# A change to a kernel

A Trainium2 kernel in raw Bass. Each change is traced through the code before it is run; then its result is given, and at the end why.

## The inputs

From the reference program:

~~~python
kernel_name = 'mk_flamingo_gated_d1_seqx_r8_e96fe5'
~~~

The reference program's inputs, by name, type and shape:

~~~text
x: float32 [16, 64, 512]
ctx_1024: float32 [16, 64, 128]
g_xattn: float32 [1]
g_ffn: float32 [1]
L0_xattn_Wq: float32 [64, 64]
L0_xattn_Wk: float32 [64, 64]
L0_xattn_Wv: float32 [64, 64]
L0_xattn_Wskip: float32 [64, 64]
L0_ffn_c1_w: float32 [16, 512]
L0_ffn_c2_w: float32 [1792, 16]
L0_ffn_w1: float32 [1792, 512]
L0_ffn_w2t: float32 [1792, 512]
~~~

## The kernel

This version passes the check below. Parts that the changes do not touch are left out, as marked.

~~~python
import concourse.bass as bass
from concourse import mybir
from contextlib import ExitStack
def flamingo_gated_layer(
    nc: bass.Bass,
    x: bass.AP,
    ctx: bass.AP,
    g_xattn: bass.AP,
    g_ffn: bass.AP,
    Wq: bass.AP,
    Wk: bass.AP,
    Wv: bass.AP,
    Wskip: bass.AP,
    c1_w: bass.AP,
    c2_w: bass.AP,
    w1: bass.AP,
    w2t: bass.AP,
    out: bass.AP,
):
# ... lines 20 to 25 left out
    P = 128
    B, C, N = x.shape
    M = ctx.shape[2]
    R = c1_w.shape[0]
    F = w1.shape[0]
    BLK = 32
    TILES = B * C // P
    PAIR = P // C
    ND = N // P
    NF = F // P
    GF = 4
    GROUPS = [(g, min(GF, NF - g)) for g in range(0, NF, GF)]
    NG = len(GROUPS)
# ... lines 39 to 44 stand in the diff
    w1_rows = w1.rearrange("(k p) n -> p k n", p=P)
    w2_rows = w2t.rearrange("(k p) n -> p k n", p=P)
    c2_rows = c2_w.rearrange("(k p) r -> p k r", p=P)
    stack = ExitStack()
    with stack:
        def sb(name, shape, dt=f32):
            return stack.enter_context(nc.sbuf_tensor(name, shape, dt))
        def bank(name):
            return stack.enter_context(nc.psum_tensor(name, [P, 512], f32))
        def sem(name):
            return stack.enter_context(nc.semaphore(name))
        w1T_hi = sb("w1T_hi", [P, ND, F], f32r)
        w1T_lo = sb("w1T_lo", [P, ND, F], f32r)
# ... lines 58 to 65 stand in the diff
        WT_lo = sb("WT_lo", [P, 2, P], f32r)
        ident = sb("ident", [P, P])
# ... lines 68 to 92 stand in the diff
        probs = sb("probs", [P, ND, PAIR, M])
        PT_hi = sb("PT_hi", [P, PAIR, N], f32r)
        PT_lo = sb("PT_lo", [P, PAIR, N], f32r)
        stats2 = sb("stats2", [P, 6])
        mv2 = sb("mv2", [P, 2])
        rstd2 = sb("rstd2", [P, 1])
        xf = sb("xf", [P, N])
        xfT_hi = sb("xfT_hi", [P, ND, P], f32r)
        xfT_lo = sb("xfT_lo", [P, ND, P], f32r)
        t_parts = sb("t_parts", [P, P], f32r)
        blk_max = sb("blk_max", [P, GW // BLK])
        is_max = sb("is_max", [P, GW], bf16)
        first = sb("first", [P, 2, GW], bf16)
        h = sb("h", [P, 2, GW])
# ... lines 107 to 113 stand in the diff
        ffn_ps = bank("ffn")
        att_ps = [bank("att0"), bank("att1")]
        s_x = [sem("x0_in"), sem("xrest_in")]
# ... lines 117 to 124 stand in the diff
        consts_ready = sem("consts_ready")
        tanh_ready = sem("tanh_ready")
        wprod_ready = sem("wprod_ready")
        whi_ready = sem("whi_ready")
        wlo_ready = sem("wlo_ready")
# ... lines 130 to 137 stand in the diff
        c2_top_ready = sem("c2_top_ready")
        c2_parts_ready = sem("c2_parts_ready")
# ... lines 140 to 147 stand in the diff
        up_lo_ready = sem("up_lo_ready")
        ctx_hi_ready = sem("ctx_hi_ready")
        ctx_lo_ready = sem("ctx_lo_ready")
        AV_done = sem("AV_done")
        AV_hi_ready = sem("AV_hi_ready")
        AV_lo_ready = sem("AV_lo_ready")
# ... lines 154 to 161 left out
        xattn_done = sem("xattn_done")
# ... lines 163 to 165 left out
        var1_ready = sem("var1_ready")
# ... lines 167 to 173 left out
        t_hi_ready = sem("t_hi_ready")
        t_ready = sem("t_ready")
# ... lines 176 to 182 left out
        hT_hi_ready = sem("hT_hi_ready")
        hT_lo_ready = sem("hT_lo_ready")
        ffn_done = sem("ffn_done")
        out_ready = sem("out_ready")
# ... lines 187 to 194 stand in the diff
            return buf[:, bass.ds(t, 1), :].rearrange("p o w -> p (o w)")
        def three_passes(ps, lhs_hi, lhs_lo, rhs_hi, rhs_lo, start=True, stop=True):
            nc.tensor.matmul(ps, lhs_hi, rhs_hi, start=start, stop=False)
            nc.tensor.matmul(ps, lhs_hi, rhs_lo, start=False, stop=False)
            return nc.tensor.matmul(ps, lhs_lo, rhs_hi, start=False, stop=stop)
        block = stack.enter_context(nc.Block())
# ... lines 201 to 229 stand in the diff
            sp.wait_ge(s_out, 16 * TILES)
        @block.gpsimd
        def _(pool):
            nc.gpsimd.memset(W_bd[:], 0.0).then_inc(zeroed, 1)
# ... lines 234 to 250 stand in the diff
                pool.wait_ge(var2_ready, t + 1)
                nc.gpsimd.tensor_tensor(rstd2[:], rstd2[:], minus_half[:], ALU.pow).then_inc(rstd2_ready, 1)
            def up_low(t):
                pool.wait_ge(up_hi_ready, t + 1)
                nc.gpsimd.tensor_tensor(up_lo[:], up[:], up_hi[:].bitcast(f32), ALU.subtract).then_inc(up_lo_ready, 1)
            def normalise(t):
                for half in range(2):
                    pool.wait_ge(inv_sum_ready, t * 2 + half + 1)
                    js = slice(half * ND // 2, (half + 1) * ND // 2)
                    cols = slice(half * ND * PAIR // 2, (half + 1) * ND * PAIR // 2)
# ... lines 261 to 280 stand in the diff
                rstd2_step(t)
        @block.scalar
        def _(act):
            act.dma_start(c2_raw[:], c2_rows).then_inc(s_c, 16)
            for r in range(REP):
# ... lines 286 to 306 stand in the diff
                    for jj in range(ND // 2):
                        for b in range(PAIR):
                            j = half * ND // 2 + jj
                            col = j * PAIR + b
                            at = (jj * PAIR + b) * M
                            last = nc.scalar.activation(probs[:, j, b, :], att_ps[half][:, at:at + M], ACT.Exp,
                                                        bias=neg_max[:, col:col + 1],
                                                        accum_out=row_sum[:, col:col + 1])
                    last.then_inc(exp_ready, 1)
            def PT_high(t):
                for b in range(PAIR):
                    act.wait_ge(probs_turned, t * 2 + b + 1)
                    nc.scalar.activation(PT_hi[:, b, :], att_ps[b][:], ACT.Copy).then_inc(PT_hi_ready, 1)
            def xfT_high(t):
                act.wait_ge(xf_turned, t + 1)
# ... lines 322 to 366 stand in the diff
        @block.vector
        def _(dve):
# ... lines 369 to 396 stand in the diff
                    w = ND * PAIR // 2
                    nc.vector.tensor_reduce(neg_max[:, half * w:(half + 1) * w],
                                            att_ps[half][:].rearrange("p (k m) -> p k m", m=M), AX.X, ALU.max,
                                            negate=True).then_inc(neg_max_ready, 1)
            def inv_sums(t):
                for half in range(2):
                    w = ND * PAIR // 2
                    dve.wait_ge(exp_ready, t * 2 + half + 1)
                    nc.vector.reciprocal(inv_sum[:, half * w:(half + 1) * w], row_sum[:, half * w:(half + 1) * w]
                                         ).then_inc(inv_sum_ready, 1)
            def PT_low(t):
                for b in range(PAIR):
                    dve.wait_ge(PT_hi_ready, t * 2 + b + 1)
                    nc.vector.tensor_tensor(PT_lo[:, b, :], att_ps[b][:], PT_hi[:, b, :].bitcast(f32), ALU.subtract
                                            ).then_inc(PT_lo_ready, 1)
            def x2_step(t):
# ... lines 413 to 422 stand in the diff
                dve.wait_ge(rstd2_ready, t + 1)
                nc.vector.tensor_scalar(xf[:], at_tile(rows, t), mv2[:, 0:1], rstd2[:], ALU.subtract, ALU.mult).then_inc(xf_ready, 1)
            def xfT_low(t):
# ... lines 426 to 436 stand in the diff
                blocks = inter_ps[g % 2][:, 0:w].rearrange("p (b i) -> p b i", i=BLK)
                nc.vector.tensor_reduce(blk_max[:, 0:w // BLK], blocks, AX.X, ALU.max).then_inc(blk_max_ready, 1)
                dve.wait_ge(blk_max_ready, n + 1)
# ... lines 440 to 445 stand in the diff
            def mask(t, g):
                w = GROUPS[g][1] * P
                n = t * NG + g
                dve.wait_ge(H_done, n + 1)
                dve.wait_ge(first_ready, n + 1)
                nc.vector.scalar_tensor_tensor(h[:, g % 2, 0:w], first[:, g % 2, 0:w], 1.0, H_ps[g % 2][:, 0:w],
                                               ALU.is_equal, ALU.mult).then_inc(h_ready, 1)
            def hT_low(t, g):
                w = GROUPS[g][1] * P
                dve.wait_ge(hT_hi_ready, t * NG + g + 1)
                nc.vector.scalar_tensor_tensor(hT_lo[:, g % 2, 0:w], turn_ps[:, 0:w], 0.0, hT_hi[:, g % 2, 0:w].bitcast(f32),
                                               ALU.max, ALU.subtract).then_inc(hT_lo_ready, 1)
            def result(t):
# ... lines 459 to 524 stand in the diff
            choose(t, 0)
            choose(t, 1)
            for g in range(NG):
                mask(t, g)
                hT_low(t, g)
                if g + 2 < NG:
                    choose(t, g + 2)
            result(t)
        @block.tensor
        def _(pe):
# ... lines 535 to 553 stand in the diff
                for b in range(PAIR):
                    for j in range(ND):
                        last = nc.tensor.transpose(att_ps[b][:, j * P:(j + 1) * P], probs[:, j, b, :], ident[:])
                    last.then_inc(probs_turned, 1)
            def xattn(t):
                pe.wait_ge(PT_lo_ready, t * 2 + 1)
# ... lines 560 to 566 stand in the diff
                pe.wait_ge(xf_ready, t + 1)
                for d in range(ND):
                    last = nc.tensor.transpose(H_ps[0][:, d * P:(d + 1) * P], xf[:, d * P:(d + 1) * P], ident[:])
                last.then_inc(xf_turned, 1)
# ... lines 571 to 579 stand in the diff
                if g == 0:
                    pe.wait_ge(t_ready, t + 1)
                if g >= 2:
                    pe.wait_ge(is_max_ready, t * NG + g - 1)
                nc.tensor.matmul(inter_ps[g % 2][:, 0:n * P], t_parts[:], c2T[:, k0 * P:(k0 + n) * P],
                                 start=True, stop=True).then_inc(inter_done, 1)
            def H(t, g):
                k0, n = GROUPS[g]
                fs = slice(k0 * P, (k0 + n) * P)
                if g >= 2:
                    pe.wait_ge(h_ready, t * NG + g - 1)
                for d in range(ND):
                    last = three_passes(H_ps[g % 2][:, 0:n * P], xfT_hi[:, d, :], xfT_lo[:, d, :], w1T_hi[:, d, fs], w1T_lo[:, d, fs],
                                        d == 0, d == ND - 1)
                last.then_inc(H_done, 1)
            def turn_h(t, g):
                pe.wait_ge(h_ready, t * NG + g + 1)
                if g >= 1:
                    pe.wait_ge(hT_lo_ready, t * NG + g)
                for k in range(GROUPS[g][1]):
                    ks = slice(k * P, (k + 1) * P)
                    last = nc.tensor.transpose(turn_ps[:, ks], h[:, g % 2, ks], ident[:])
                last.then_inc(h_turned, 1)
# ... lines 603 to 631 stand in the diff
                for k in range(n):
                    last = nc.tensor.transpose(inter_ps[g % 2][:, k * P:(k + 1) * P],
# ... lines 634 to 678 stand in the diff
            inter(t, 0)
            inter(t, 1)
            H(t, 0)
            H(t, 1)
            for g in range(NG):
                turn_h(t, g)
                if g + 2 < NG:
                    inter(t, g + 2)
                    H(t, g + 2)
                down(t, g)
_INS = ['x', 'ctx_1024', 'g_xattn', 'g_ffn', 'L0_xattn_Wq', 'L0_xattn_Wk', 'L0_xattn_Wv', 'L0_xattn_Wskip',
# ... lines 690 to 705 left out
~~~

## The check

Each version is built for the chip and then run in the instruction-level simulator with its race detector on. The run must end, and the outputs must be finite and agree with the reference within bounds. A version can fail by a data race, a semaphore race, a deadlock, NaN or inf, wrong values, a read of memory that it has not written, or a refusal by the build. The simulator fills memory that was never written with NaN and refuses most reads of bytes that still belong to an earlier tile.

## Change 1, to the kernel above

~~~diff
--- before.py
+++ after.py
@@ -39,6 +39,8 @@
     GW = GF * P
     EPS = 1e-5
     REP = P // R
+    W1_SLOTS = TILES - 1
+    W2_SLOTS = 4
     x_rows = x.rearrange("(t b) c n -> (b c) t n", b=PAIR)
     out_rows = out.rearrange("(t b) c n -> (b c) t n", b=PAIR)
     ctx_rows = ctx.rearrange("(t b) c m -> (b c) t m", b=PAIR)
@@ -58,8 +60,7 @@
         w2_hi = sb("w2_hi", [P, NF, N], f32r)
         w2_lo = sb("w2_lo", [P, NF, N], f32r)
         c2T = sb("c2T", [P, F], f32r)
-        c1T_hi = sb("c1T_hi", [P, ND * P], f32r)
-        c1T_lo = sb("c1T_lo", [P, ND * P], f32r)
+        c1T_parts = sb("c1T_parts", [P, ND, 2, P // 2], f32r)
         G_hi = sb("G_hi", [P, P], f32r)
         G_lo = sb("G_lo", [P, P], f32r)
         WT_hi = sb("WT_hi", [P, 2, P], f32r)
@@ -68,25 +69,31 @@
         doubling = sb("doubling", [P, GW], bf16)
         minus_half = sb("minus_half", [P, 1])
         eps = sb("eps", [P, 1])
+        over_n = sb("over_n", [P, 1])
+        minus_over_n = sb("minus_over_n", [P, 1])
         gates = sb("gates", [P, 2])
         tanh_g = sb("tanh_g", [P, 2])
+        W_in = sb("W_in", [P, 4, C])
         W_bd = sb("W_bd", [P, 4, P])
         c2_raw = sb("c2_raw", [P, NF, R])
-        c2_top = sb("c2_top", [P, NF, R], f32r)
-        c2_parts = sb("c2_parts", [P, NF + 1, 4, R])
-        w2_stage = sb("w2_stage", [P, 2, N])
+        w2_stage = sb("w2_stage", [P, W2_SLOTS, N])
         rows = sb("rows", [P, TILES, N])
-        stats1 = sb("stats1", [P, 6])
-        mv1 = sb("mv1", [P, 2])
+        x_sum = sb("x_sum", [P, 1])
+        neg_mean = sb("neg_mean", [P, 1])
+        square_sum = sb("square_sum", [P, 1])
+        var_eps = sb("var_eps", [P, 1])
         rstd1 = sb("rstd1", [P, 1])
+        centred = sb("centred", [P, N])
         up = sb("up", [P, N])
         up_hi = sb("up_hi", [P, N], f32r)
         up_lo = sb("up_lo", [P, N], f32r)
         ctx_all = sb("ctx_all", [P, TILES, M])
-        ctx_hi = sb("ctx_hi", [P, PAIR * M], f32r)
-        ctx_lo = sb("ctx_lo", [P, PAIR * M], f32r)
-        AV_hi = sb("AV_hi", [P, 4, P], f32r)
-        AV_lo = sb("AV_lo", [P, 4, P], f32r)
+        ctx_hi = sb("ctx_hi", [P, M], f32r)
+        ctx_lo = sb("ctx_lo", [P, M], f32r)
+        A_hi = sb("A_hi", [P, PAIR * M], f32r)
+        A_lo = sb("A_lo", [P, PAIR * M], f32r)
+        v_hi = sb("v_hi", [P, 2 * PAIR, C], f32r)
+        v_lo = sb("v_lo", [P, 2 * PAIR, C], f32r)
         neg_max = sb("neg_max", [P, ND * PAIR])
         row_sum = sb("row_sum", [P, ND * PAIR])
         inv_sum = sb("inv_sum", [P, ND * PAIR])
@@ -107,7 +114,7 @@
         hT_hi = sb("hT_hi", [P, 2, GW], f32r)
         hT_lo = sb("hT_lo", [P, 2, GW], f32r)
         c1_rep = xf
-        w1_stage = h
+        c2_parts = h[:].rearrange("p a b -> p (a b)")[:, 0:(NF + 1) * 4 * R].rearrange("p (k a r) -> p k a r", a=4, r=R)
         inter_ps = [bank("inter0"), bank("inter1")]
         H_ps = [bank("H0"), bank("H1")]
         turn_ps = bank("turn")
@@ -117,8 +124,8 @@
         s_small = sem("small_in")
         s_c = sem("c_in")
         s_ctx = sem("ctx_in")
-        s_w1 = [sem("w1_even_in"), sem("w1_odd_in")]
-        s_w2 = [sem("w2_even_in"), sem("w2_odd_in")]
+        s_w1 = [sem(f"w1_slot{n}_in") for n in range(W1_SLOTS)]
+        s_w2 = [sem(f"w2_slot{n}_in") for n in range(W2_SLOTS)]
         s_out = sem("out_written")
         zeroed = sem("zeroed")
         ident_ready = sem("ident_ready")
@@ -130,8 +137,10 @@
         w1_turned = sem("w1_turned")
         w1_hi_ready = sem("w1_hi_ready")
         w1_lo_ready = sem("w1_lo_ready")
+        W_bd_ready = sem("W_bd_ready")
         w2_hi_ready = sem("w2_hi_ready")
-        w2_lo_ready = sem("w2_lo_ready")
+        w2_lo_even_ready = sem("w2_lo_even_ready")
+        w2_lo_odd_ready = sem("w2_lo_odd_ready")
         c1_turned = sem("c1_turned")
         c1_hi_ready = sem("c1_hi_ready")
         c1_lo_ready = sem("c1_lo_ready")
@@ -140,8 +149,10 @@
         c2_turned = sem("c2_turned")
         c2_ready = sem("c2_ready")
         consts2_ready = sem("consts2_ready")
-        stats1_ready = sem("stats1_ready")
-        mv1_ready = sem("mv1_ready")
+        x_sum_ready = sem("x_sum_ready")
+        neg_mean_ready = sem("neg_mean_ready")
+        centred_ready = sem("centred_ready")
+        square_sum_ready = sem("square_sum_ready")
         rstd1_ready = sem("rstd1_ready")
         up_ready = sem("up_ready")
         up_hi_ready = sem("up_hi_ready")
@@ -187,8 +198,11 @@
         def wait_past(eng, semaphore, n):
             if not isinstance(n, int) or n > 0:
                 eng.wait_ge(semaphore, n)
+        CONSTS = 9
         def flat(buf):
             return buf[:].rearrange("p a b -> p (a b)")
+        def flat2(ap):
+            return ap.rearrange("p a b -> p (a b)")
         def chunks(ps):
             return ps[:].rearrange("p (d f) -> p d f", d=ND)
         def at_tile(buf, t):
@@ -201,29 +215,24 @@
         @block.sync
         def _(sp):
             sp.dma_start(rows[:, 0, :], x_rows[:, 0, :]).then_inc(s_x[0], 16)
-            sp.wait_ge(zeroed, 1)
             for n, w in enumerate((Wk, Wq, Wv, Wskip)):
                 for b in range(PAIR):
-                    sp.dma_start(W_bd[b * C:(b + 1) * C, n, b * C:(b + 1) * C], w).then_inc(s_small, 16)
+                    sp.dma_start(W_in[b * C:(b + 1) * C, n, :], w).then_inc(s_small, 16)
             sp.dma_start(ctx_all[:], ctx_rows).then_inc(s_ctx, 16)
-            def load_w1(k, slot):
-                sp.dma_start(w1_stage[:, slot, :], w1_rows[:, bass.ds(k, 1), :].rearrange("p o n -> p (o n)")
-                             ).then_inc(s_w1[slot], 16)
-            def load_w2(k, slot):
-                sp.dma_start(w2_stage[:, slot, :], w2_rows[:, bass.ds(k, 1), :].rearrange("p o n -> p (o n)")
-                             ).then_inc(s_w2[slot], 16)
-            for slot in range(2):
-                load_w1(slot, slot)
-            for slot in range(2):
-                load_w2(slot, slot)
-            sp.dma_start(rows[:, 1:, :], x_rows[:, 1:, :]).then_inc(s_x[1], 16)
-            with sp.Fori(1, NF // 2) as i:
-                for slot in range(2):
-                    sp.wait_ge(w1_turned, i * 2 + slot - 1)
-                    load_w1(i * 2 + slot, slot)
-                for slot in range(2):
-                    sp.wait_ge(w2_lo_ready, i * 2 + slot - 1)
-                    load_w2(i * 2 + slot, slot)
+            for k in range(NF):
+                slot = k % W1_SLOTS
+                if k >= W1_SLOTS:
+                    sp.wait_ge(w1_turned, k - W1_SLOTS + 1)
+                sp.dma_start(rows[:, 1 + slot, :], w1_rows[:, k, :]).then_inc(s_w1[slot], 16)
+            for k in range(NF):
+                slot = k % W2_SLOTS
+                if k >= W2_SLOTS:
+                    sp.wait_ge(w2_lo_odd_ready if k % 2 else w2_lo_even_ready, (k - W2_SLOTS) // 2 + 1)
+                sp.dma_start(w2_stage[:, slot, :], w2_rows[:, k, :]).then_inc(s_w2[slot], 16)
+                if k == 7:
+                    sp.wait_ge(w1_turned, NF)
+                    sp.dma_start(rows[:, 1, :], x_rows[:, 1, :]).then_inc(s_x[1], 16)
+            sp.dma_start(rows[:, 2:, :], x_rows[:, 2:, :]).then_inc(s_x[1], 16)
             with sp.Fori(0, TILES) as t:
                 sp.wait_ge(out_ready, t + 1)
                 sp.dma_start(out_rows[:, bass.ds(t, 1), :], rows[:, bass.ds(t, 1), :]).then_inc(s_out, 16)
@@ -234,17 +243,27 @@
             nc.gpsimd.memset(ident[:], 0.0).then_inc(zeroed, 1)
             nc.gpsimd.memset(minus_half[:], -0.5).then_inc(consts_ready, 1)
             nc.gpsimd.memset(eps[:], EPS).then_inc(consts_ready, 1)
-            nc.gpsimd.memset(ctx_hi[:].bitcast(f32), 0.0).then_inc(consts_ready, 1)
-            nc.gpsimd.memset(ctx_lo[:].bitcast(f32), 0.0).then_inc(consts_ready, 1)
+            nc.gpsimd.memset(over_n[:], 1.0 / N).then_inc(consts_ready, 1)
+            nc.gpsimd.memset(minus_over_n[:], -1.0 / N).then_inc(consts_ready, 1)
             nc.gpsimd.memset(c2_parts[:, NF, :, :], 0.0).then_inc(consts_ready, 1)
+            for buf in (A_hi[:], A_lo[:], v_hi[:], v_lo[:]):
+                nc.gpsimd.memset(buf.bitcast(f32), 0.0).then_inc(consts_ready, 1)
             pool.wait_ge(zeroed, 2)
             nc.gpsimd.affine_select(out=ident[:], in_=ident[:], compare_op=ALU.not_equal, fill=1.0, base=0,
                                     pattern=[[-1, P]], channel_multiplier=1).then_inc(ident_ready, 1)
+            def mean1(t):
+                pool.wait_ge(x_sum_ready, t + 1)
+                nc.gpsimd.tensor_tensor(neg_mean[:], x_sum[:], minus_over_n[:], ALU.mult).then_inc(neg_mean_ready, 1)
             def rstd1_step(t):
-                pool.wait_ge(mv1_ready, t + 1)
-                nc.gpsimd.tensor_tensor(rstd1[:], mv1[:, 1:2], eps[:], ALU.add).then_inc(var1_ready, 1)
-                pool.wait_ge(var1_ready, t + 1)
-                nc.gpsimd.tensor_tensor(rstd1[:], rstd1[:], minus_half[:], ALU.pow).then_inc(rstd1_ready, 1)
+                pool.wait_ge(square_sum_ready, t + 1)
+                nc.gpsimd.tensor_tensor(var_eps[:], square_sum[:], over_n[:], ALU.mult).then_inc(var1_ready, 1)
+                pool.wait_ge(var1_ready, t * 2 + 1)
+                nc.gpsimd.tensor_tensor(var_eps[:], var_eps[:], eps[:], ALU.add).then_inc(var1_ready, 1)
+                pool.wait_ge(var1_ready, t * 2 + 2)
+                nc.gpsimd.tensor_tensor(rstd1[:], var_eps[:], minus_half[:], ALU.pow).then_inc(rstd1_ready, 1)
+            def ctx_low(t):
+                pool.wait_ge(ctx_hi_ready, t + 1)
+                nc.gpsimd.tensor_tensor(ctx_lo[:], at_tile(ctx_all, t), ctx_hi[:].bitcast(f32), ALU.subtract).then_inc(ctx_lo_ready, 1)
             def rstd2_step(t):
                 pool.wait_ge(mv2_ready, t + 1)
                 nc.gpsimd.tensor_tensor(rstd2[:], mv2[:, 1:2], eps[:], ALU.add).then_inc(var2_ready, 1)
@@ -261,20 +280,25 @@
                     pr = probs[:, js, :, :].rearrange("p j b m -> p (j b) m")
                     nc.gpsimd.tensor_tensor(pr, pr, inv_sum[:, cols].unsqueeze(2).to_broadcast([P, ND * PAIR // 2, M]),
                                             ALU.mult).then_inc(probs_ready, 1)
-            pool.wait_ge(consts_ready, 5)
+            def w2_low(k):
+                slot = k % W2_SLOTS
+                pool.wait_ge(w2_hi_ready, k + 1)
+                nc.gpsimd.tensor_tensor(w2_lo[:, k, :], w2_stage[:, slot, :], w2_hi[:, k, :].bitcast(f32),
+                                        ALU.subtract).then_inc(w2_lo_even_ready, 1)
+            pool.wait_ge(consts_ready, CONSTS)
+            mean1(0)
+            ctx_low(0)
             rstd1_step(0)
             up_low(0)
             normalise(0)
+            for k in (0, 2):
+                w2_low(k)
             rstd2_step(0)
-            with pool.Fori(0, NF // 2) as i:
-                for slot in range(2):
-                    k = i * 2 + slot
-                    pool.wait_ge(s_w2[slot], i * 16 + 16)
-                    nc.gpsimd.tensor_copy(at_tile(w2_hi, k), w2_stage[:, slot, :]).then_inc(w2_hi_ready, 1)
-                    pool.wait_ge(w2_hi_ready, k + 1)
-                    nc.gpsimd.tensor_tensor(at_tile(w2_lo, k), w2_stage[:, slot, :], at_tile(w2_hi, k).bitcast(f32),
-                                            ALU.subtract).then_inc(w2_lo_ready, 1)
+            for k in range(4, NF, 2):
+                w2_low(k)
             with pool.Fori(1, TILES) as t:
+                ctx_low(t)
+                mean1(t)
                 rstd1_step(t)
                 up_low(t)
                 normalise(t)
@@ -286,21 +310,26 @@
                 act.dma_start(c1_rep[r * R:(r + 1) * R, :], c1_w).then_inc(s_c, 16)
             act.dma_start(gates[:, 0:1], g_xattn.unsqueeze(0).to_broadcast([P, 1])).then_inc(s_c, 16)
             act.dma_start(gates[:, 1:2], g_ffn.unsqueeze(0).to_broadcast([P, 1])).then_inc(s_c, 16)
-            act.wait_ge(s_c, 16 * (3 + REP))
-            nc.scalar.activation(tanh_g[:], gates[:], ACT.Tanh).then_inc(tanh_ready, 1)
-            def up_high(t):
+            def norm1(t):
+                nc.scalar.activation(centred[:], at_tile(rows, t), ACT.Copy, accum_out=x_sum[:]).then_inc(x_sum_ready, 1)
+                ctx_high(t)
+                act.wait_ge(neg_mean_ready, t + 1)
+                nc.scalar.activation(centred[:], centred[:], ACT.Identity, bias=neg_mean[:]).then_inc(centred_ready, 1)
+                act.wait_ge(centred_ready, t + 1)
+                nc.scalar.activation(up[:], centred[:], ACT.Square, accum_out=square_sum[:]).then_inc(square_sum_ready, 1)
+                act.wait_ge(rstd1_ready, t + 1)
+                nc.scalar.activation(up[:], centred[:], ACT.Copy, scale=rstd1[:]).then_inc(up_ready, 1)
                 act.wait_ge(up_ready, t + 1)
-                wait_past(act, xattn_done, t)
                 nc.scalar.activation(up_hi[:], up[:], ACT.Copy).then_inc(up_hi_ready, 1)
             def ctx_high(t):
-                wait_past(act, AV_done, t)
-                for b in range(PAIR):
-                    rs, cs = slice(b * C, (b + 1) * C), slice(b * M, (b + 1) * M)
-                    last = nc.scalar.activation(ctx_hi[rs, cs], at_tile(ctx_all, t)[rs, :], ACT.Copy)
-                last.then_inc(ctx_hi_ready, 1)
+                nc.scalar.activation(ctx_hi[:], at_tile(ctx_all, t), ACT.Copy).then_inc(ctx_hi_ready, 1)
             def AV_high(t):
                 act.wait_ge(AV_done, t + 1)
-                nc.scalar.activation(flat(AV_hi), att_ps[0][:], ACT.Copy).then_inc(AV_hi_ready, 1)
+                for b in range(PAIR):
+                    rs = slice(b * C, (b + 1) * C)
+                    nc.scalar.activation(A_hi[rs, b * M:(b + 1) * M], att_ps[0][rs, 0:M], ACT.Copy)
+                nc.scalar.activation(v_hi[:, 0:2 * PAIR:PAIR + 1, :], att_ps[0][:, M:2 * M].rearrange("p (b c) -> p b c", b=PAIR),
+                                     ACT.Copy).then_inc(AV_hi_ready, 1)
             def exps(t):
                 for half in range(2):
                     act.wait_ge(neg_max_ready, t * 2 + half + 1)
@@ -322,45 +351,60 @@
                 nc.scalar.activation(flat(xfT_hi), H_ps[0][:], ACT.Copy).then_inc(xfT_hi_ready, 1)
             def t_high(t):
                 act.wait_ge(t_done, t + 1)
-                nc.scalar.activation(t_parts[0:C, :], inter_ps[0][0:C, 0:P], ACT.Copy).then_inc(t_hi_ready, 1)
+                nc.scalar.activation(t_parts[:], inter_ps[0][:, 0:P], ACT.Copy).then_inc(t_hi_ready, 1)
             def hT_high(t, g):
                 w = GROUPS[g][1] * P
                 act.wait_ge(h_turned, t * NG + g + 1)
                 nc.scalar.activation(hT_hi[:, g % 2, 0:w], turn_ps[:, 0:w], ACT.Relu).then_inc(hT_hi_ready, 1)
+            def w1_high(k0, k1):
+                for k in range(k0, k1):
+                    act.wait_ge(w1_turned, k + 1)
+                    nc.scalar.activation(w1T_hi[:, :, k * P:(k + 1) * P], chunks(H_ps[k % 2]), ACT.Copy).then_inc(w1_hi_ready, 1)
+            def w2_high(k0, k1):
+                for k in range(k0, k1):
+                    slot = k % W2_SLOTS
+                    act.wait_ge(s_w2[slot], 16 * (k // W2_SLOTS + 1))
+                    nc.scalar.activation(w2_hi[:, k, :], w2_stage[:, slot, :], ACT.Copy).then_inc(w2_hi_ready, 1)
+            act.wait_ge(s_x[0], 16)
+            act.wait_ge(s_ctx, 16)
+            norm1(0)
             act.wait_ge(wprod_ready, 1)
             nc.scalar.activation(G_hi[:], H_ps[0][:, 0:P], ACT.Copy, scale=float(C) ** -0.5).then_inc(whi_ready, 1)
             act.wait_ge(wprod_ready, 2)
             nc.scalar.activation(flat(WT_hi), H_ps[1][:, 0:2 * P], ACT.Copy).then_inc(whi_ready, 1)
+            act.wait_ge(consts_ready, CONSTS)
+            AV_high(0)
             act.wait_ge(c1_turned, 1)
-            nc.scalar.activation(c1T_hi[:], turn_ps[:], ACT.Copy).then_inc(c1_hi_ready, 1)
-            act.wait_ge(s_ctx, 16)
-            act.wait_ge(consts_ready, 5)
-            ctx_high(0)
-            up_high(0)
-            AV_high(0)
+            nc.scalar.activation(c1T_parts[:, :, 0, :], chunks(turn_ps)[:, :, 0:P // 2], ACT.Copy).then_inc(c1_hi_ready, 1)
+            act.wait_ge(s_c, 16 * (3 + REP))
+            nc.scalar.activation(tanh_g[:], gates[:], ACT.Tanh).then_inc(tanh_ready, 1)
+            w1_high(0, 2)
             exps(0)
+            w1_high(2, 7)
             for g, (k0, n) in enumerate(GROUPS):
                 act.wait_ge(c2_turned, g + 1)
-                nc.scalar.activation(c2T[:, k0 * P:(k0 + n) * P], inter_ps[g % 2][:, 0:n * P], ACT.Copy).then_inc(c2_ready, 1)
+                for half in range(2):
+                    last = nc.scalar.activation(c2T[half * C:(half + 1) * C, k0 * P:(k0 + n) * P], inter_ps[g % 2][0:C, 0:n * P],
+                                                ACT.Copy)
+                last.then_inc(c2_ready, 1)
             PT_high(0)
+            w1_high(7, NF)
+            w2_high(0, 6)
             xfT_high(0)
+            w2_high(6, 10)
             t_high(0)
-            with act.Fori(0, NF // 2) as i:
-                for slot in range(2):
-                    k = i * 2 + slot
-                    act.wait_ge(w1_turned, k + 1)
-                    nc.scalar.activation(w1T_hi[:, :, bass.ds(k * P, P)], chunks(H_ps[slot]), ACT.Copy).then_inc(w1_hi_ready, 1)
+            w2_high(10, NF)
+            act.wait_ge(s_x[1], 32)
             with act.Fori(0, TILES - 1) as t:
-                ctx_high(t + 1)
-                up_high(t + 1)
+                norm1(t + 1)
                 AV_high(t + 1)
                 hT_high(t, 0)
+                hT_high(t, 1)
                 exps(t + 1)
-                hT_high(t, 1)
                 PT_high(t + 1)
                 hT_high(t, 2)
+                hT_high(t, 3)
                 xfT_high(t + 1)
-                hT_high(t, 3)
                 t_high(t + 1)
             for g in range(NG):
                 hT_high(TILES - 1, g)
@@ -369,28 +413,13 @@
             nc.vector.memset(doubling[:], 2.0).then_inc(consts2_ready, 1)
             dve.wait_ge(consts2_ready, 1)
             nc.vector.memset(doubling[:].rearrange("p (b i) -> p b i", i=BLK)[:, :, 0:1], 0.0).then_inc(consts2_ready, 1)
-            nc.vector.memset(t_parts[C:P, :].bitcast(f32), 0.0).then_inc(consts2_ready, 1)
-            def norm1(t):
-                one_more = t + 1 if isinstance(t, int) else nc.vector.to_reg(t + 1)
-                nc.vector.bn_stats(stats1[:], at_tile(rows, t)).then_inc(stats1_ready, 1)
-                dve.wait_ge(consts2_ready, 3)
-                dve.wait_ge(stats1_ready, one_more)
-                nc.vector.bn_aggr(mv1[:], stats1[:]).then_inc(mv1_ready, 1)
-            def up_step(t):
-                dve.wait_ge(rstd1_ready, t + 1)
-                wait_past(dve, up_lo_ready, t)
-                nc.vector.tensor_scalar(up[:], at_tile(rows, t), mv1[:, 0:1], rstd1[:], ALU.subtract, ALU.mult).then_inc(up_ready, 1)
-            def ctx_low(t):
-                dve.wait_ge(ctx_hi_ready, t + 1)
-                wait_past(dve, AV_done, t)
+            def AV_low(t):
+                dve.wait_ge(AV_hi_ready, t + 1)
                 for b in range(PAIR):
                     rs, cs = slice(b * C, (b + 1) * C), slice(b * M, (b + 1) * M)
-                    last = nc.vector.tensor_tensor(ctx_lo[rs, cs], at_tile(ctx_all, t)[rs, :], ctx_hi[rs, cs].bitcast(f32),
-                                                   ALU.subtract)
-                last.then_inc(ctx_lo_ready, 1)
-            def AV_low(t):
-                dve.wait_ge(AV_hi_ready, t + 1)
-                nc.vector.tensor_tensor(flat(AV_lo), att_ps[0][:], flat(AV_hi).bitcast(f32), ALU.subtract).then_inc(AV_lo_ready, 1)
+                    nc.vector.tensor_tensor(A_lo[rs, cs], att_ps[0][rs, 0:M], A_hi[rs, cs].bitcast(f32), ALU.subtract)
+                nc.vector.tensor_tensor(v_lo[:, 0:2 * PAIR:PAIR + 1, :], att_ps[0][:, M:2 * M].rearrange("p (b c) -> p b c", b=PAIR),
+                                        v_hi[:, 0:2 * PAIR:PAIR + 1, :].bitcast(f32), ALU.subtract).then_inc(AV_lo_ready, 1)
             def row_max(t):
                 dve.wait_ge(energy_done, t + 1)
                 for half in range(2):
@@ -413,10 +442,10 @@
                 dve.wait_ge(xattn_done, t + 1)
                 nc.vector.scalar_tensor_tensor(at_tile(rows, t), att_ps[0][:], tanh_g[:, 0:1], at_tile(rows, t),
                                                ALU.mult, ALU.add).then_inc(x2_ready, 1)
-                dve.wait_ge(consts2_ready, 3)
+                dve.wait_ge(consts2_ready, 2)
                 dve.wait_ge(x2_ready, t + 1)
                 nc.vector.bn_stats(stats2[:], at_tile(rows, t)).then_inc(stats2_ready, 1)
-                dve.wait_ge(consts2_ready, 3)
+                dve.wait_ge(consts2_ready, 2)
                 dve.wait_ge(stats2_ready, t + 1)
                 nc.vector.bn_aggr(mv2[:], stats2[:]).then_inc(mv2_ready, 1)
             def xf_step(t):
@@ -426,11 +455,24 @@
                 dve.wait_ge(xfT_hi_ready, t + 1)
                 nc.vector.tensor_tensor(flat(xfT_lo), H_ps[0][:], flat(xfT_hi).bitcast(f32), ALU.subtract).then_inc(xfT_lo_ready, 1)
             def t_low(t):
-                dve.wait_ge(t_hi_ready, t + 1)
-                rs = slice(C // 2, C)
-                nc.vector.tensor_tensor(t_parts[rs, :], inter_ps[0][rs, 0:P], t_parts[rs, :].bitcast(f32), ALU.subtract
-                                        ).then_inc(t_ready, 1)
+                for rs in (slice(P // 4, P // 2), slice(3 * P // 4, P)):
+                    last = nc.vector.tensor_tensor(t_parts[rs, :], inter_ps[0][rs, 0:P], t_parts[rs, :].bitcast(f32), ALU.subtract)
+                last.then_inc(t_ready, 1)
+            def w1_low(k0, k1):
+                for k in range(k0, k1):
+                    ks = slice(k * P, (k + 1) * P)
+                    dve.wait_ge(w1_hi_ready, k + 1)
+                    nc.vector.tensor_tensor(w1T_lo[:, :, ks], chunks(H_ps[k % 2]), w1T_hi[:, :, ks].bitcast(f32), ALU.subtract
+                                            ).then_inc(w1_lo_ready, 1)
+            def w2_low(k0, k1):
+                for k in range(k0, k1, 2):
+                    dve.wait_ge(w2_hi_ready, k + 1)
+                    nc.vector.tensor_tensor(w2_lo[:, k, :], w2_stage[:, k % W2_SLOTS, :], w2_hi[:, k, :].bitcast(f32), ALU.subtract
+                                            ).then_inc(w2_lo_odd_ready, 1)
             def choose(t, g):
+                find_max(t, g)
+                scan(t, g)
+            def find_max(t, g):
                 w = GROUPS[g][1] * P
                 n = t * NG + g
                 dve.wait_ge(inter_done, n + 1)
@@ -440,6 +482,9 @@
                 nc.vector.tensor_tensor(is_max[:, 0:w].rearrange("p (b i) -> p b i", i=BLK), blocks,
                                         blk_max[:, 0:w // BLK].unsqueeze(2).to_broadcast([P, w // BLK, BLK]),
                                         ALU.is_equal).then_inc(is_max_ready, 1)
+            def scan(t, g):
+                w = GROUPS[g][1] * P
+                n = t * NG + g
                 dve.wait_ge(is_max_ready, n + 1)
                 nc.vector.tensor_tensor_scan(first[:, g % 2, 0:w], doubling[:, 0:w], is_max[:, 0:w], 0.0,
                                              ALU.mult, ALU.add).then_inc(first_ready, 1)
@@ -459,66 +504,64 @@
                 dve.wait_ge(ffn_done, t + 1)
                 nc.vector.scalar_tensor_tensor(at_tile(rows, t), ffn_ps[:], tanh_g[:, 1:2], at_tile(rows, t),
                                                ALU.mult, ALU.add).then_inc(out_ready, 1)
-            dve.wait_ge(s_x[0], 16)
-            norm1(0)
-            up_step(0)
-            dve.wait_ge(consts_ready, 5)
-            ctx_low(0)
-            dve.wait_ge(s_c, 16 * (3 + REP))
-            nc.vector.tensor_copy(c2_top[:], c2_raw[:]).then_inc(c2_top_ready, 1)
-            dve.wait_ge(c2_top_ready, 1)
-            for part in range(4):
-                if part % 2 == 0:
-                    nc.vector.tensor_copy(c2_parts[:, 0:NF, part, :], c2_top[:].bitcast(f32)).then_inc(c2_parts_ready, 1)
-                else:
-                    nc.vector.tensor_tensor(c2_parts[:, 0:NF, part, :], c2_raw[:], c2_top[:].bitcast(f32), ALU.subtract
-                                            ).then_inc(c2_parts_ready, 1)
+            nc.vector.memset(W_bd[:], 0.0).then_inc(consts2_ready, 1)
+            dve.wait_ge(consts2_ready, 3)
+            dve.wait_ge(s_small, 16 * 4 * PAIR)
+            for b in range(PAIR):
+                rs = slice(b * C, (b + 1) * C)
+                nc.vector.tensor_copy(W_bd[rs, :, b * C:(b + 1) * C], W_in[rs, :, :]).then_inc(W_bd_ready, 1)
+            dve.wait_ge(s_c, 16)
+            for part in (0, 2):
+                nc.vector.tensor_copy(c2_parts[:, 0:NF, part, :].bitcast(f32r), c2_raw[:]).then_inc(c2_parts_ready, 1)
+            dve.wait_ge(c2_parts_ready, 1)
+            for part in (1, 3):
+                nc.vector.tensor_tensor(c2_parts[:, 0:NF, part, :], c2_raw[:], c2_parts[:, 0:NF, 0, :], ALU.subtract
+                                        ).then_inc(c2_parts_ready, 1)
             dve.wait_ge(whi_ready, 1)
             nc.vector.scalar_tensor_tensor(G_lo[:], H_ps[0][:, 0:P], float(C) ** -0.5, G_hi[:].bitcast(f32),
                                            ALU.mult, ALU.subtract).then_inc(wlo_ready, 1)
             dve.wait_ge(whi_ready, 2)
             nc.vector.tensor_tensor(flat(WT_lo), H_ps[1][:, 0:2 * P], flat(WT_hi).bitcast(f32), ALU.subtract).then_inc(wlo_ready, 1)
+            dve.wait_ge(consts_ready, CONSTS)
+            AV_low(0)
             dve.wait_ge(c1_hi_ready, 1)
-            nc.vector.tensor_tensor(c1T_lo[:], turn_ps[:], c1T_hi[:].bitcast(f32), ALU.subtract).then_inc(c1_lo_ready, 1)
-            AV_low(0)
+            nc.vector.tensor_tensor(c1T_parts[:, :, 1, :], chunks(turn_ps)[:, :, P // 2:P], c1T_parts[:, :, 0, :].bitcast(f32),
+                                    ALU.subtract).then_inc(c1_lo_ready, 1)
+            w1_low(0, 2)
             row_max(0)
             inv_sums(0)
+            w1_low(2, 7)
             PT_low(0)
             dve.wait_ge(tanh_ready, 1)
+            w1_low(7, NF)
             x2_step(0)
+            w2_low(1, 6)
             xf_step(0)
             xfT_low(0)
+            w2_low(7, 10)
             t_low(0)
-            with dve.Fori(0, NF // 2) as i:
-                for slot in range(2):
-                    k = i * 2 + slot
-                    dve.wait_ge(w1_hi_ready, k + 1)
-                    nc.vector.tensor_tensor(w1T_lo[:, :, bass.ds(k * P, P)], chunks(H_ps[slot]),
-                                            w1T_hi[:, :, bass.ds(k * P, P)].bitcast(f32), ALU.subtract).then_inc(w1_lo_ready, 1)
-            dve.wait_ge(s_x[1], 16)
+            w2_low(11, NF)
             with dve.Fori(0, TILES - 1) as t:
-                norm1(t + 1)
-                ctx_low(t + 1)
                 choose(t, 0)
-                up_step(t + 1)
-                choose(t, 1)
+                mask(t, 0)
+                find_max(t, 1)
                 AV_low(t + 1)
-                mask(t, 0)
+                hT_low(t, 0)
+                scan(t, 1)
                 mask(t, 1)
                 row_max(t + 1)
-                hT_low(t, 0)
+                hT_low(t, 1)
                 choose(t, 2)
                 inv_sums(t + 1)
                 mask(t, 2)
-                hT_low(t, 1)
                 PT_low(t + 1)
                 choose(t, 3)
+                hT_low(t, 2)
+                mask(t, 3)
                 x2_step(t + 1)
-                mask(t, 3)
-                hT_low(t, 2)
                 xf_step(t + 1)
+                hT_low(t, 3)
                 xfT_low(t + 1)
-                hT_low(t, 3)
                 t_low(t + 1)
                 result(t)
             t = TILES - 1
@@ -535,19 +578,15 @@
             def AV(t):
                 pe.wait_ge(ctx_lo_ready, t + 1)
                 wait_past(pe, x2_ready, t)
-                three_passes(att_ps[0][:, 0:PAIR * M], G_hi[:], G_lo[:], ctx_hi[:], ctx_lo[:])
-                for b in range(PAIR):
-                    ms = slice(b * M, (b + 1) * M)
-                    cs = slice((PAIR + b) * P, (PAIR + b + 1) * P)
-                    last = three_passes(att_ps[0][:, cs], ctx_hi[:, ms], ctx_lo[:, ms], WT_hi[:, 0, :], WT_lo[:, 0, :])
-                last.then_inc(AV_done, 1)
+                three_passes(att_ps[0][:, 0:M], G_hi[:], G_lo[:], ctx_hi[:], ctx_lo[:])
+                three_passes(att_ps[0][:, M:2 * M], ctx_hi[:], ctx_lo[:], WT_hi[:, 0, :], WT_lo[:, 0, :]).then_inc(AV_done, 1)
             def energy(t):
                 pe.wait_ge(AV_lo_ready, t + 1)
                 pe.wait_ge(up_lo_ready, t + 1)
                 for j in range(ND):
                     js = slice(j * P, (j + 1) * P)
                     cs = slice(j % 2 * PAIR * M, (j % 2 + 1) * PAIR * M)
-                    last = three_passes(att_ps[j // 2][:, cs], up_hi[:, js], up_lo[:, js], AV_hi[:, 0:PAIR, :], AV_lo[:, 0:PAIR, :])
+                    last = three_passes(att_ps[j // 2][:, cs], up_hi[:, js], up_lo[:, js], A_hi[:], A_lo[:])
                 last.then_inc(energy_done, 1)
             def turn_probs(t):
                 pe.wait_ge(probs_ready, t * 2 + 2)
@@ -560,7 +599,8 @@
                 three_passes(att_ps[0][:], WT_hi[:, 1, :], WT_lo[:, 1, :], up_hi[:], up_lo[:], True, False)
                 for b in range(PAIR):
                     pe.wait_ge(PT_lo_ready, t * 2 + b + 1)
-                    last = three_passes(att_ps[0][:], AV_hi[:, PAIR + b, :], AV_lo[:, PAIR + b, :], PT_hi[:, b, :], PT_lo[:, b, :],
+                    vs = slice(PAIR * b, PAIR * (b + 1))
+                    last = three_passes(att_ps[0][:], flat2(v_hi[:, vs, :]), flat2(v_lo[:, vs, :]), PT_hi[:, b, :], PT_lo[:, b, :],
                                         False, b == PAIR - 1)
                 last.then_inc(xattn_done, 1)
             def turn_xf(t):
@@ -571,9 +611,9 @@
             def low_rank(t):
                 pe.wait_ge(xfT_lo_ready, t + 1)
                 for d in range(ND):
-                    ds = slice(d * P, (d + 1) * P)
-                    last = three_passes(inter_ps[0][:, 0:P], c1T_hi[:, ds], c1T_lo[:, ds], xfT_hi[:, d, :], xfT_lo[:, d, :],
-                                        d == 0, d == ND - 1)
+                    c1 = flat2(c1T_parts[:, d, :, :])
+                    nc.tensor.matmul(inter_ps[0][:, 0:P], c1, xfT_hi[:, d, :], start=d == 0, stop=False)
+                    last = nc.tensor.matmul(inter_ps[0][:, 0:P], c1, xfT_lo[:, d, :], start=False, stop=d == ND - 1)
                 last.then_inc(t_done, 1)
             def inter(t, g):
                 k0, n = GROUPS[g]
@@ -603,29 +643,40 @@
             def down(t, g):
                 k0, n = GROUPS[g]
                 pe.wait_ge(hT_lo_ready, t * NG + g + 1)
-                pe.wait_ge(w2_lo_ready, k0 + n)
+                pe.wait_ge(w2_lo_even_ready, (k0 + n) // 2)
+                pe.wait_ge(w2_lo_odd_ready, (k0 + n) // 2)
                 for k in range(n):
                     ks = slice(k * P, (k + 1) * P)
                     last = three_passes(ffn_ps[:], hT_hi[:, g % 2, ks], hT_lo[:, g % 2, ks], w2_hi[:, k0 + k, :], w2_lo[:, k0 + k, :],
                                         k0 + k == 0, k0 + k == NF - 1)
                 if g == NG - 1:
                     last.then_inc(ffn_done, 1)
+            def turn_w1(k0, k1):
+                for k in range(k0, k1):
+                    slot = k % W1_SLOTS
+                    pe.wait_ge(s_w1[slot], 16 * (k // W1_SLOTS + 1))
+                    if k >= 2:
+                        pe.wait_ge(w1_lo_ready, k - 1)
+                    for d in range(ND):
+                        last = nc.tensor.transpose(H_ps[k % 2][:, d * P:(d + 1) * P], rows[:, 1 + slot, d * P:(d + 1) * P], ident[:])
+                    last.then_inc(w1_turned, 1)
             pe.wait_ge(ident_ready, 1)
-            pe.wait_ge(consts2_ready, 3)
-            pe.wait_ge(s_small, 16 * 4 * PAIR)
+            pe.wait_ge(W_bd_ready, 2)
             nc.tensor.matmul(H_ps[0][:, 0:P], W_bd[:, 0, :], W_bd[:, 1, :], start=True, stop=True).then_inc(wprod_ready, 1)
             for n in range(2):
                 last = nc.tensor.transpose(H_ps[1][:, n * P:(n + 1) * P], W_bd[:, 2 + n, :], ident[:])
             last.then_inc(wprod_ready, 1)
+            pe.wait_ge(wlo_ready, 2)
+            AV(0)
             pe.wait_ge(s_c, 16 * (3 + REP))
             for d in range(ND):
                 last = nc.tensor.transpose(turn_ps[:, d * P:(d + 1) * P], c1_rep[:, d * P:(d + 1) * P], ident[:])
             last.then_inc(c1_turned, 1)
-            pe.wait_ge(wlo_ready, 2)
-            AV(0)
+            turn_w1(0, 2)
             energy(0)
+            turn_w1(2, 7)
             pe.wait_ge(c2_parts_ready, 4)
-            pe.wait_ge(consts_ready, 5)
+            pe.wait_ge(consts_ready, CONSTS)
             for g, (k0, n) in enumerate(GROUPS):
                 if g >= 2:
                     pe.wait_ge(c2_ready, g - 1)
@@ -634,45 +685,35 @@
                                                c2_parts[:, k0 + k:k0 + k + 2, :, :].rearrange("p k a r -> p (k a r)"), ident[:])
                 last.then_inc(c2_turned, 1)
             turn_probs(0)
+            turn_w1(7, 10)
             xattn(0)
+            turn_w1(10, NF)
+            pe.wait_ge(w1_lo_ready, NF)
             turn_xf(0)
             pe.wait_ge(c1_lo_ready, 1)
             pe.wait_ge(c2_ready, NG)
             low_rank(0)
-            for k in range(2):
-                pe.wait_ge(s_w1[k], 16)
-                for d in range(ND):
-                    last = nc.tensor.transpose(H_ps[k][:, d * P:(d + 1) * P], w1_stage[:, k, d * P:(d + 1) * P], ident[:])
-                last.then_inc(w1_turned, 1)
-            with pe.Fori(1, NF // 2) as i:
-                for slot in range(2):
-                    pe.wait_ge(s_w1[slot], i * 16 + 16)
-                    pe.wait_ge(w1_lo_ready, i * 2 + slot - 1)
-                    for d in range(ND):
-                        last = nc.tensor.transpose(H_ps[slot][:, d * P:(d + 1) * P], w1_stage[:, slot, d * P:(d + 1) * P], ident[:])
-                    last.then_inc(w1_turned, 1)
-            pe.wait_ge(w1_lo_ready, NF)
             with pe.Fori(0, TILES - 1) as t:
                 inter(t, 0)
                 inter(t, 1)
+                H(t, 0)
                 AV(t + 1)
-                H(t, 0)
+                turn_h(t, 0)
                 H(t, 1)
+                inter(t, 2)
                 energy(t + 1)
-                turn_h(t, 0)
-                inter(t, 2)
+                turn_h(t, 1)
+                inter(t, 3)
+                down(t, 0)
                 H(t, 2)
-                down(t, 0)
-                turn_h(t, 1)
                 turn_probs(t + 1)
-                inter(t, 3)
+                turn_h(t, 2)
                 H(t, 3)
                 xattn(t + 1)
                 down(t, 1)
-                turn_h(t, 2)
+                turn_h(t, 3)
+                turn_xf(t + 1)
                 down(t, 2)
-                turn_xf(t + 1)
-                turn_h(t, 3)
                 low_rank(t + 1)
                 down(t, 3)
             t = TILES - 1
~~~

### Trace

1. Hunks in order.
- Constants `W1_SLOTS = TILES - 1`, `W2_SLOTS = 4`.
- SBUF: `c1T_parts`, `over_n`, `minus_over_n`, `W_in`, four-slot `w2_stage`, `x_sum`, `neg_mean`, `square_sum`, `var_eps`, `centred`, A/v halves.
- `c2_parts` becomes a view of `h`.
- Semaphores: one per w1/w2 slot, `W_bd_ready`, even/odd `w2_lo`, norm1 names.
- Sync: W goes to `W_in`; w1 is staged in `rows[:, 1+slot]`; w2 uses four slots; x rest is split.
- Pool: nine constants, `mean1`, `rstd1_step`, `ctx_low`, even `w2_low`.
- Scalar: `norm1`, new `AV_high`, `t_high`, `w1_high`, `w2_high`, new order.
- Vector: `AV_low`, `t_low`, `w1_low`, odd `w2_low`, split `choose`, a `W_bd` memset and copies, `c2_parts` built in place, new order.
- Tensor: `AV`, `energy`, `low_rank`, `turn_w1`, new order.

2. Sizes. `chunks` of a 512-column bank with 128-wide pieces gives ND = 4; PAIR = 2 and C = 64 fit `slice(P // 4, P // 2)`. Loop bodies use g = 0..3, so NG = 4 and NF = 16. R = 8 (the name says r8), REP = 16. `c2_parts` takes 17·4·8 = 544 floats of the 1024 in `h`. It fits.

3. CONSTS: minus_half, eps, over_n, minus_over_n, c2_parts tail make 5; the loop over four buffers makes 9. The count agrees.

4. w1 ring. Load k waits `w1_turned` ≥ k−W1_SLOTS+1, which means the transpose of the slot's former chunk finished. `turn_w1` waits that slot's own semaphore. Banks: k writes `H_ps[k % 2]` after `w1_lo_ready` ≥ k−1, so chunk k−2 is fully read. For k = 0 and 1, `pe.wait_ge(wlo_ready, 2)` covers the G and WT readers. `turn_xf(0)` follows `w1_lo_ready` NF. Can the order deadlock? Turn 9 needs `w1_low(7)`, placed after `PT_low(0)`, whose transposes precede turn 7 on the tensor queue. No cycle.

5. k = 4 waits even ≥ 1, k = 5 odd ≥ 1, k = 7 odd ≥ 2 (chunk 3). k = 8 needs even ≥ 3, i.e. chunk 4, done by pool after `rstd2_step(0)`, which depends on `x2_step(0)` and not on w2. k = 15 needs odd ≥ 6 (chunk 11), done after `t_low(0)`; `w2_high(10, NF)` reaches 11 because load 11 needs chunk 7, and what is issued before it needs chunks 4 to 6 and `w1_turned` NF, not chunk 11. The ring progresses. Pool alone raises even, vector alone raises odd.

6. x rest. Row 1 is loaded after `w1_turned` NF, and `rows[:, 2:]` later on the same issuing queue. `act.wait_ge(s_x[1], 32)` asks for both totals. Vector reaches these rows through up_hi, up_lo and xattn_done, so the removed vector wait is replaced transitively.

7. Who writes `W_bd`? The vector program adds `nc.vector.memset(W_bd[:], 0.0).then_inc(consts2_ready, 1)` and copies from `W_in`. Was pool's old memset removed? The printed `nc.gpsimd.memset(W_bd[:], 0.0).then_inc(zeroed, 1)` is outside the diff; the pool hunk begins at the next line, with the `ident` memset, and still waits `zeroed` 2. Two engines therefore write the same full tensor.

8. Does anything order those writes? Before its memset, vector waits only `consts2_ready` ≥ 1, raised by itself. Before the copies it waits `consts2_ready` 3 and `s_small` 128 (8 DMAs × 16). The sync DMAs into `W_in` no longer wait `zeroed`: that wait was deleted. So neither wait carries pool's completion. The Trainium skill's architecture overview says the engines run in parallel and synchronise only through semaphores. Pool memset against vector memset, and against both vector copies, is an unordered write-write pair. The tensor engine's `ident_ready` wait orders only its own reads after pool's memset. This is a data race on every schedule.

9. `dve.wait_ge(s_c, 16)`, intended for `c2_raw`. The scalar queue issues c2_raw, 16 c1 copies and two gate copies, all on `s_c`, with no wait between. Can another copy supply the 16? The Trainium skill's DMA page says completion is not FIFO per issuing engine and that increments of DMAs sharing one semaphore can fill a wait early. So 16 does not prove `c2_raw` landed. This is a second fault, of the semaphore kind, reached after the `W_bd` writes in the vector stream.

10. `t_low`. The diff deletes `dve.wait_ge(t_hi_ready, t + 1)`, and the new body has no wait. Could an earlier one serve? At tile 0 the last is `w2_low(7, 10)`, needing `w2_hi_ready` 10; scalar raises that before `t_high(0)`. Later it is `xfT_low`'s `xfT_hi_ready`, also before `t_high`. Vector thus reads and rewrites `t_parts[32:64]` and `[96:128]` while scalar may still be writing them, and both may be reading bank inter0. An early read at tile 0 would even meet unwritten bytes. Another data race, later in the run.

11. Norm chain: x_sum, neg_mean, centred, square_sum and rstd1 each have a wait, and `var1_ready` steps 2t+1, 2t+2 match two increments per tile. `up` overwrites the squares only behind the wait for `rstd1_ready`, which pool raises after its own wait for `square_sum_ready`. The next tile's `up_hi` write follows `AV_high(t)`, `exps`, and `xfT_high(t)`, the last reached through xf_turned after xattn. These close.

12. Ranking. The `W_bd` overlap occurs among the first instructions of pool and vector, without any semaphore path, and holds on every schedule. The `s_c` wait comes next in the vector stream, and the unguarded `t_low` much later. The forecast is a data race first; a checker that reports semaphore ambiguity earlier would instead name `s_c`.

Verdict before the run: it fails with a data race (chance of passing: 3 in 100).

### Result

The version failed with a data race.

~~~text
RaceCondition: Single-core race (core 0)
WRITE(W_bd) without proper synchronization with prior op WRITE(W_bd) which is Pool instruction #5, but this WRITE is only synchronized with Pool instructions through #4.
Prior Instruction I-134 :  PL Memset out=[dt.float32@W_bd_set:[[512, 128], [1, 512]]] mode=Const constant=0  update:S[zeroed]++1
Current Instruction I-442 : DVE Memset out=[dt.float32@W_bd_set:[[512, 128], [1, 512]]] mode=Const constant=0  update:S[consts2_ready]++1
~~~

## Trying a fix

Steps 7 and 8 found this: prior I-134 is Pool's kept `W_bd` memset, instruction #5; DVE's I-442 is ordered only through Pool #4. Drop Pool's memset and lower its `zeroed` wait to 1. Steps 9 and 10 need the full `s_c` total and the `t_hi_ready` wait.

~~~diff
--- before.py
+++ after.py
@@ -240,5 +240,4 @@
         @block.gpsimd
         def _(pool):
-            nc.gpsimd.memset(W_bd[:], 0.0).then_inc(zeroed, 1)
             nc.gpsimd.memset(ident[:], 0.0).then_inc(zeroed, 1)
             nc.gpsimd.memset(minus_half[:], -0.5).then_inc(consts_ready, 1)
@@ -249,5 +248,5 @@
             for buf in (A_hi[:], A_lo[:], v_hi[:], v_lo[:]):
                 nc.gpsimd.memset(buf.bitcast(f32), 0.0).then_inc(consts_ready, 1)
-            pool.wait_ge(zeroed, 2)
+            pool.wait_ge(zeroed, 1)
             nc.gpsimd.affine_select(out=ident[:], in_=ident[:], compare_op=ALU.not_equal, fill=1.0, base=0,
                                     pattern=[[-1, P]], channel_multiplier=1).then_inc(ident_ready, 1)
@@ -456,4 +455,5 @@
                 nc.vector.tensor_tensor(flat(xfT_lo), H_ps[0][:], flat(xfT_hi).bitcast(f32), ALU.subtract).then_inc(xfT_lo_ready, 1)
             def t_low(t):
+                dve.wait_ge(t_hi_ready, t + 1)
                 for rs in (slice(P // 4, P // 2), slice(3 * P // 4, P)):
                     last = nc.vector.tensor_tensor(t_parts[rs, :], inter_ps[0][rs, 0:P], t_parts[rs, :].bitcast(f32), ALU.subtract)
@@ -511,5 +511,5 @@
                 rs = slice(b * C, (b + 1) * C)
                 nc.vector.tensor_copy(W_bd[rs, :, b * C:(b + 1) * C], W_in[rs, :, :]).then_inc(W_bd_ready, 1)
-            dve.wait_ge(s_c, 16)
+            dve.wait_ge(s_c, 16 * (3 + REP))
             for part in (0, 2):
                 nc.vector.tensor_copy(c2_parts[:, 0:NF, part, :].bitcast(f32r), c2_raw[:]).then_inc(c2_parts_ready, 1)
~~~

`W_bd` is left with one zeroing engine, whose copies follow it; the single remaining `zeroed` increment meets its wait. The `s_c` total covers every transfer on that semaphore, and `t_low` again follows `t_high`. Neither added wait closes a cycle, because scalar issues its transfers first and `t_high` needs only the earlier `xfT_low`. The remaining risk is a further fault that the early stop hid, in the reused buffers or the new order. Chance of passing: 82 in 100.

The patched version passed the check.

The run confirms that the four edits together pass the check; the patched version was not run on a chip. The patch cures the `W_bd` fault. The `s_c` and `t_low` edits were not tested alone. The full `s_c` total gives up preparing `c2_parts` before the other copies land; a semaphore for `c2_raw` would keep that. The forecast's "needs only the earlier `xfT_low`" is false: `low_rank` also waits `c1_lo_ready` and `c2_ready`.

## Why change 1 failed

The rule is in the architecture page of the Trainium skill: engines run in parallel, and only semaphores order them. In the starting kernel only Pool cleared `W_bd`, and `sp.wait_ge(zeroed, 1)` held back the DMAs that filled it. The change deleted that wait.

On a chip, the two zero fills alone agree, but nothing orders Pool's fill before Vector's copies of the weights either. A late fill would erase them and give wrong values. That needs Pool to run late, past the arrival of eight DMAs; not run on a chip.

The trace in hindsight. Steps 7 and 8 decided it and hold. Recounts agree on 9 constants, 8 DMAs giving 128 and `consts2_ready` 3. The sizes in step 2 are inferred, and its step from NG = 4 to NF = 16 does not follow: with GF = 4, NG = 4 allows NF from 13 to 16. A transpose into all 128 partitions of `inter_ps` from 2·4·R columns points to R = 16 rather than 8; `c2_parts` would then fit the 1024 floats of `h` only up to NF = 15, so 544 is not established. REP would be 8, so the 16 `c1_w` copies of step 9 are not established either; its point needs only several transfers on `s_c`. The odd count 6 in step 5 is what the formula gives for k = 15, a load that exists only if NF is 16. The first run settles the `W_bd` pair only. It did not reach the shared `s_c` of step 9 or the missing `t_hi_ready` wait of step 10; the patched version mends both, but no run showed either as a fault.

To carry over. When a change moves a buffer's initialisation to another engine, look for the old initialisation outside the diff. Either remove it and adjust the waits that count it, or check that a semaphore orders it before the new engine's memset and copies, above all if the old wait on it was deleted.
